# A change to a kernel

A Trainium2 kernel in raw Bass. Each change is traced through the code before it is run; then its result is given, and at the end why.

## The kernel

This version passes the check below. Parts that the changes do not touch are left out, as marked.

~~~python
import math
from contextlib import ExitStack
import concourse.bass as bass
from concourse import mybir
ALU = mybir.AluOpType
ACT = mybir.ActivationFunctionType
F32 = mybir.dt.float32
AX_X = mybir.AxisListType.X
P = 128
T = 4
BT = P * T
C = 128
NH = 8
HD = C // NH
NT = NH - 1
NC = 4
DEPTH = 3
E = 8
HID = 512
HC = HID // P
QKV = 3 * C
PROJ = QKV + E
GQ = 2 * T
ANGLES = dict(gamma=(0, 128), eta=(128, 112), theta=(240, 21), turn=(261, 8), twop=(269, 16), p=(285, 16), qw=(301, 4))
NANG = 305
TWO_PI = 2.0 * math.pi
PI_HI = 6.28125
PI_MID = 0.0019350051879882812
PI_LO = TWO_PI - PI_HI - PI_MID
ROUND = 1.5 * 2.0 ** 23
PI_IN = 3.1415925
class Blk:
    def __init__(self, pair, slot):
        self.pair, self.slot = pair, slot
        self.value = pair * 2 + slot
        self.number = self.value if type(pair) is int else None
    def plus(self, n):
        return Blk(self.pair + (self.slot + n) // 2, (self.slot + n) % 2)
    def older(self, n):
        return self.number is None or self.number >= n
    def exists(self, nblocks):
        return self.number is None or 0 <= self.number < nblocks
class Signal:
    def __init__(self, sem, per):
        self.sem, self.per = sem, per
    def value(self, k, n=None):
        return k.value * self.per + (self.per if n is None else n)
class SlotSignal:
# ... lines 49 to 52 left out
    def value(self, k):
        return k.pair * 16 + 16
def bc_mid(ap, n):
    return ap.unsqueeze(1).to_broadcast([ap.shape[0], n, ap.shape[1]])
def bc_last(ap, n):
    return ap.unsqueeze(2).to_broadcast([ap.shape[0], ap.shape[1], n])
def build(nc, query, W_qkv, b_qkv, W_out, b_out, quantum_weights, photonic_phases, entanglement_gates,
          superposition_logits, Wg, W1, b1, W2, b2, out):
    B, S, _ = query.shape
    NB = B * S // BT
    LOOP_FROM, LOOP_TO = 1, NB // 2 - 1
    x_dram = query.rearrange("b s c -> (b s) c")
    out_dram = out.rearrange("b s c -> (b s) c")
    with ExitStack() as ctx:
        def sb(name, shape):
            return ctx.enter_context(nc.sbuf_tensor(name, shape, F32))
        def psum(name, shape):
            return ctx.enter_context(nc.psum_tensor(name, shape, F32))
        def sem(name):
            return ctx.enter_context(nc.semaphore(name))
# ... lines 73 to 80 left out
        w2 = sb("w2", [P, E, HC, C])
# ... lines 82 to 157 left out
        measT = sb("measT", [P, BT])
        hid = sb("hid", [P, 2, HC, BT])
        wqkv_rows = hid[:, 0, 0, 0:QKV].rearrange("p (r c) -> p r c", r=3)
        wout_rows = hid[:, 0, 0, QKV:QKV + C]
        gated = sb("gated", [P, 2, T, C])
        yacc = sb("yacc", [P, 2, T, C])
        ps_h = psum("ps_h", [P, 2, 512])
        ps_y = psum("ps_y", [P, 2, 512])
        ps_proj = psum("ps_proj", [P, 2, 512])
        ps_t = psum("ps_t", [P, 512])
# ... lines 168 to 174 left out
        setup_psum = sem("setup_psum")
        setup_copied = sem("setup_copied")
        const_step = sem("const_step")
        angles_reduced = sem("angles_reduced")
# ... lines 179 to 187 left out
        xT_psum = signal("xT_psum")
        xnT_ready = signal("xnT_ready")
        proj_psum = signal("proj_psum", T)
        qkv_ready = signal("qkv_ready", T)
# ... lines 192 to 218 left out
        u_ready = signal("u_ready", 2 * T)
        hidden_psum = signal("hidden_psum", E * HC)
        hidden_ready = signal("hidden_ready", E * HC)
        expert_psum = signal("expert_psum", E)
        gated_ready = signal("gated_ready", E)
        y_added = signal("y_added", E)
        cwT_psum = signal("cwT_psum")
        cwT_ready = signal("cwT_ready")
        abs_ready = signal("abs_ready", T)
        sgn_ready = signal("sgn_ready", T)
        clip_ready = signal("clip_ready")
        mix_ready = signal("mix_ready", NC)
        msum_step = signal("msum_step", NC - 1)
        meas_ready = signal("meas_ready")
        mT_psum = signal("mT_psum")
        mT_ready = signal("mT_ready")
        o_psum = signal("o_psum")
        out_ready = signal("out_ready")
        stored = SlotSignal([sem("stored_0"), sem("stored_1")])
        block = ctx.enter_context(nc.Block())
        def run_steps(eng, step):
            for n in range(-1, 2 * LOOP_FROM):
                step(Blk(n // 2, n % 2))
            with eng.Fori(LOOP_FROM, LOOP_TO) as pair:
                for slot in range(2):
                    step(Blk(pair, slot))
            for n in range(2 * LOOP_TO, NB + 1):
                step(Blk(n // 2, n % 2))
        def ang_of(table, name):
            at, n = ANGLES[name]
            return table[:, at:at + n]
        def heads(ap):
            return ap.rearrange("p g (h d) -> p g h d", d=HD)
        @block.sync
        def _(sp):
            def load_x(k):
                if k.older(2):
                    sp.wait_ge(y_added.sem, y_added.value(k.plus(-2), 1))
                src = x_dram[bass.ds(k.value * BT, BT), :].rearrange("(t p) c -> p t c", p=P)
                sp.dma_start(x_sb[:, k.slot], src).then_inc(x_loaded.of(k), 16)
            def store(k):
                sp.wait_ge(out_ready.sem, out_ready.value(k))
                dst = out_dram[bass.ds(k.value * BT, BT), :].rearrange("(t p) c -> p t c", p=P)
                sp.dma_start(dst, yacc[:, k.slot]).then_inc(stored.of(k), 16)
            load_x(Blk(0, 0))
            sp.dma_start(wqkv_rows, W_qkv.rearrange("(r p) c -> p r c", p=P)).then_inc(weights_in, 16)
            sp.dma_start(wout_rows, W_out).then_inc(weights_in, 16)
            sp.dma_start(w_proj[:, QKV:PROJ], Wg).then_inc(weights_in, 16)
            flat = photonic_phases.rearrange("a b -> (a b)")
            diag = flat[0:(HD - 1) * (C + 1) + 1:C + 1]
            sp.dma_start(prow[:, 0:16], diag.unsqueeze(0), allow_slow_non_contiguous=True).then_inc(params_in, 16)
            sp.dma_start(prow[:, 16:112], entanglement_gates.rearrange("a b c -> (a b c)").unsqueeze(0)).then_inc(params_in, 16)
            sp.dma_start(prow[:, 112:116], quantum_weights[:, 0, 0].unsqueeze(0), allow_slow_non_contiguous=True).then_inc(params_in, 16)
            sp.dma_start(prow[:, 116:120], superposition_logits.unsqueeze(0)).then_inc(params_in, 16)
            sp.dma_start(b_proj[:, 0:QKV], b_qkv.unsqueeze(0)).then_inc(small_in, 16)
            sp.dma_start(b1_rows[:], b1.rearrange("e (c p) -> (e c) p", p=P)).then_inc(small_in, 16)
            sp.dma_start(b_rows[0:E, :], b2).then_inc(small_in, 16)
            sp.dma_start(b_rows[E:E + 1, :], b_out.unsqueeze(0)).then_inc(small_in, 16)
            sp.dma_start(w1[:], W1.rearrange("e c h -> c e h")).then_inc(experts_in, 16)
            sp.dma_start(w2[:], W2.rearrange("e (c p) n -> p e c n", p=P)).then_inc(experts_in, 16)
            def step(k):
                if k.plus(1).exists(NB) and not (k.number is not None and k.number < 0):
                    load_x(k.plus(1))
                if k.plus(-2).exists(NB):
                    store(k.plus(-2))
            run_steps(sp, step)
            store(Blk((NB - 1) // 2, (NB - 1) % 2))
            for last in (NB - 2, NB - 1):
                sp.wait_ge(stored.of(Blk(last // 2, last % 2)), stored.value(Blk(last // 2, last % 2)))
        @block.tensor
        def _(pe):
            pe.wait_ge(ident_made, 2)
            pe.wait_ge(weights_in, 48)
            for r in range(3):
                last = nc.tensor.transpose(ps_h[:, 0, r * P:(r + 1) * P], wqkv_rows[:, r, :], ident[:])
            last = nc.tensor.transpose(ps_h[:, 0, 3 * P:4 * P], wout_rows, ident[:])
            last.then_inc(setup_psum, 1)
            pe.wait_ge(params_in, 64)
            pe.wait_ge(ones_made, 1)
            nc.tensor.matmul(ps_y[:, 0, 0:120], ones[0:1, :], prow[:], start=True, stop=True).then_inc(setup_psum, 1)
            pe.wait_ge(small_in, 64)
            nc.tensor.transpose(ps_y[:, 1, 0:E * HC], b1_rows[:], ident[0:E * HC, 0:E * HC]).then_inc(setup_psum, 1)
            def hidden(k, e):
                if e == 0:
                    pe.wait_ge(xnT_ready.sem, xnT_ready.value(k))
                    if k.number == 0:
                        pe.wait_ge(experts_in, 32)
                        pe.wait_ge(setup_copied, 3)
                for c in range(HC):
                    n = e * HC + c
                    if n >= 2:
                        pe.wait_ge(hidden_ready.sem, hidden_ready.value(k, n - 1))
                    elif k.older(1):
                        pe.wait_ge(hidden_ready.sem, hidden_ready.value(k.plus(-1), E * HC + n - 1))
                    nc.tensor.matmul(ps_h[:, n % 2, :], w1[:, e, c * P:(c + 1) * P], xnT[:, k.slot, :],
                                     start=True, stop=True).then_inc(hidden_psum.sem, 1)
            def expert_out(k, e):
                if e >= 2:
                    pe.wait_ge(gated_ready.sem, gated_ready.value(k, e - 1))
                elif k.older(1):
                    pe.wait_ge(gated_ready.sem, gated_ready.value(k.plus(-1), E + e - 1))
                elif e == 0:
                    pe.wait_ge(setup_copied, 4)
                pe.wait_ge(hidden_ready.sem, hidden_ready.value(k, (e + 1) * HC))
                for t in range(T):
                    for c in range(HC):
                        last = nc.tensor.matmul(ps_y[:, e % 2, t * P:(t + 1) * P], hid[:, e % 2, c, t * P:(t + 1) * P],
                                                w2[:, e, c, :], start=(c == 0), stop=(c == HC - 1))
                last.then_inc(expert_psum.sem, 1)
            def turn_x(k):
                pe.wait_ge(xn_ready.sem, xn_ready.value(k))
                if k.older(2):
                    pe.wait_ge(cwT_ready.sem, cwT_ready.value(k.plus(-2)))
                for t in range(T):
                    last = nc.tensor.transpose(ps_t[:, t * P:(t + 1) * P], xn[:, t, :], ident[:])
                last.then_inc(xT_psum.sem, 1)
            def project(k):
                pe.wait_ge(xnT_ready.sem, xnT_ready.value(k))
                if k.number == 0:
                    pe.wait_ge(setup_copied, 3)
                    pe.wait_ge(small_in, 64)
                for t in range(T):
                    if t >= 2:
                        pe.wait_ge(sq_ready.sem, sq_ready.value(k, t - 1))
                    elif k.older(1):
                        pe.wait_ge(sq_ready.sem, sq_ready.value(k.plus(-1), T + t - 1))
                    nc.tensor.matmul(ps_proj[:, t % 2, 0:PROJ], xnT[:, k.slot, t * P:(t + 1) * P], w_proj[:],
                                     start=True, stop=False)
                    nc.tensor.matmul(ps_proj[:, t % 2, 0:PROJ], ones[0:1, :], b_proj[:],
                                     start=False, stop=True).then_inc(proj_psum.sem, 1)
            def turn_cw(k):
                pe.wait_ge(cw_ready.sem, cw_ready.value(k))
                if k.older(1):
                    pe.wait_ge(mT_ready.sem, mT_ready.value(k.plus(-1)))
                else:
                    pe.wait_ge(xnT_ready.sem, xnT_ready.value(k.plus(1)))
                for t in range(T):
                    last = nc.tensor.transpose(ps_t[0:E + 1, t * P:(t + 1) * P], cw[:, k.slot, t, :], ident[:])
                last.then_inc(cwT_psum.sem, 1)
            def turn_m(k):
                pe.wait_ge(meas_ready.sem, meas_ready.value(k))
                if k.plus(2).exists(NB):
                    pe.wait_ge(xnT_ready.sem, xnT_ready.value(k.plus(2)))
                else:
                    pe.wait_ge(cwT_ready.sem, cwT_ready.value(k))
                for t in range(T):
                    last = nc.tensor.transpose(ps_t[:, t * P:(t + 1) * P], meas[:, t, :], ident[:])
                last.then_inc(mT_psum.sem, 1)
            def project_out(k):
                pe.wait_ge(mT_ready.sem, mT_ready.value(k))
                pe.wait_ge(cwT_ready.sem, cwT_ready.value(k))
                if k.older(1):
                    pe.wait_ge(out_ready.sem, out_ready.value(k.plus(-1)))
                for t in range(T):
                    cols = slice(t * P, (t + 1) * P)
                    nc.tensor.matmul(ps_o[:, cols], measT[:, cols], w_outT[:], start=True, stop=False)
                    last = nc.tensor.matmul(ps_o[:, cols], cwT[:, k.slot, cols], b_rows[:], start=False, stop=True)
                last.then_inc(o_psum.sem, 1)
            def step(k):
                n, o = k.plus(1), k.plus(-1)
                front, main, tail = n.exists(NB), k.exists(NB), o.exists(NB)
                if main:
                    hidden(k, 0)
                if front:
                    turn_x(n)
                if main:
                    hidden(k, 1)
                    expert_out(k, 0)
                if front:
                    project(n)
                if main:
                    hidden(k, 2)
                    expert_out(k, 1)
                if tail:
                    turn_m(o)
                if main:
                    hidden(k, 3)
                    expert_out(k, 2)
                if tail:
                    project_out(o)
                if main:
                    turn_cw(k)
                    for e in range(4, E):
                        hidden(k, e)
                        expert_out(k, e - 1)
                    expert_out(k, E - 1)
            run_steps(pe, step)
        @block.scalar
        def _(act):
            act.wait_ge(setup_psum, 1)
            act.activation(w_proj[:, 0:QKV], ps_h[:, 0, 0:QKV], ACT.Copy).then_inc(setup_copied, 1)
            act.activation(w_outT[:], ps_h[:, 0, QKV:QKV + C], ACT.Copy).then_inc(setup_copied, 1)
            act.wait_ge(setup_psum, 2)
            act.activation(par[:], ps_y[:, 0, 0:120], ACT.Copy).then_inc(setup_copied, 1)
            act.wait_ge(setup_psum, 3)
            act.activation(b1_cols[:], ps_y[:, 1, 0:E * HC], ACT.Copy).then_inc(setup_copied, 1)
            act.wait_ge(angles_reduced, 1)
            act.activation(sin_t[:], rem[:], ACT.Sin).then_inc(const_act, 1)
            act.activation(kk[:], rem[:], ACT.Abs).then_inc(const_act, 1)
            act.wait_ge(angles_folded, 1)
            act.activation(cos_t[:], kk[:], ACT.Sin).then_inc(const_act, 1)
            act.wait_ge(logits_shifted, 1)
            act.activation(sup_tmp[:, 4:8], sup_tmp[:, 0:4], ACT.Exp).then_inc(const_act, 1)
            def ln_sd(k):
                act.wait_ge(ln_step.sem, ln_step.value(k, T + 6))
                if k.older(1):
                    act.wait_ge(ln_step.sem, ln_step.value(k.plus(-1)))
                if k.number == 0:
                    act.wait_ge(consts_ready, 1)
                act.activation(sd[:], moments[:, 2], ACT.Sqrt, bias=eps_ln[:, 0:1], scale=1.0 / C).then_inc(sd_ready.sem, 1)
            def copy_xT(k):
                act.wait_ge(xT_psum.sem, xT_psum.value(k))
                if k.older(2):
                    o = k.plus(-2)
                    act.wait_ge(hidden_psum.sem, hidden_psum.value(o))
                act.activation(xnT[:, k.slot, :], ps_t[:], ACT.Copy).then_inc(xnT_ready.sem, 1)
            def copy_proj(k):
                if k.older(1):
                    o = k.plus(-1)
                    act.wait_ge(v_ready.sem, v_ready.value(o))
                    act.wait_ge(a0_ready.sem, a0_ready.value(o))
                    act.wait_ge(router_step.sem, router_step.value(o, 6))
                    act.wait_ge(ss_step.sem, ss_step.value(o, 1))
                    act.wait_ge(depth1.sem, depth1.value(o))
                for t in range(T):
                    act.wait_ge(proj_psum.sem, proj_psum.value(k, t + 1))
                    act.activation(qkv[:, t, :], ps_proj[:, t % 2, 0:PROJ], ACT.Copy).then_inc(qkv_ready.sem, 1)
                    act.activation(sq[:, t, :], ps_proj[:, t % 2, 0:QKV], ACT.Square).then_inc(sq_ready.sem, 1)
            def norm_sqrt(k):
                act.wait_ge(ss_step.sem, ss_step.value(k))
                if k.older(1):
                    act.wait_ge(rnorm_step.sem, rnorm_step.value(k.plus(-1), 1))
                act.activation(norm[:], ss[:, 1, :], ACT.Sqrt).then_inc(norm_ready.sem, 1)
            def control0(k):
                act.wait_ge(a0_ready.sem, a0_ready.value(k))
                if k.older(1):
                    act.wait_ge(depth2.sem, depth2.value(k.plus(-1), 3))
                act.activation(sqx[:], a0[:, :, 0:NT * HD], ACT.Square).then_inc(ctrl0_ready.sem, 1)
            def control1(k):
                act.wait_ge(depth0.sem, depth0.value(k))
                act.activation(sqx[:], x1[:, :, 0:NT * HD], ACT.Square).then_inc(sq1_ready.sem, 1)
                act.activation(sqy[:], y1[:, :, 0:NT * HD], ACT.Square).then_inc(sq1_ready.sem, 1)
                act.activation(x2[:, :, NT * HD:C], x1[:, :, NT * HD:C], ACT.Copy).then_inc(sq1_ready.sem, 1)
                act.activation(y2[:, :, NT * HD:C], y1[:, :, NT * HD:C], ACT.Copy).then_inc(sq1_ready.sem, 1)
            def control2(k):
                act.wait_ge(depth1.sem, depth1.value(k))
                if k.older(2):
                    act.wait_ge(pat_ready.sem, pat_ready.value(k.plus(-2)))
                act.activation(sqx[:], x1[:, :, 0:NT * HD], ACT.Square).then_inc(sq2_ready.sem, 1)
                act.activation(sqy[:], y1[:, :, 0:NT * HD], ACT.Square).then_inc(sq2_ready.sem, 1)
                act.activation(fx[:, k.slot, :, NT * HD:C], x1[:, :, NT * HD:C], ACT.Copy).then_inc(sq2_ready.sem, 1)
                act.activation(fy[:, k.slot, :, NT * HD:C], y1[:, :, NT * HD:C], ACT.Copy).then_inc(sq2_ready.sem, 1)
            def router_softmax(k):
                act.wait_ge(router_diff.sem, router_diff.value(k))
                if k.older(1):
                    act.wait_ge(cw_ready.sem, cw_ready.value(k.plus(-1)))
                act.activation(r_one[:, 3, :], r_one[:, 2, :], ACT.Exp).then_inc(router_exp.sem, 1)
            def score_exp(k):
                act.wait_ge(below_step.sem, below_step.value(k))
                if k.older(1):
                    act.wait_ge(wprod_ready.sem, wprod_ready.value(k.plus(-1)))
                for c in range(NC):
                    act.activation(expo[:, :, c, :], below[:], ACT.Exp,
                                   scale=gain[:, c:c + 1]).then_inc(exp_ready.sem, 1)
            def amplitude(k):
                act.wait_ge(probs_step.sem, probs_step.value(k))
                act.activation(expo[:], expo[:], ACT.Sqrt, bias=eps_amp[:, 0:1]).then_inc(amp_ready.sem, 1)
            def abs_sign(k, t):
                act.wait_ge(u_ready.sem, u_ready.value(k, 2 * (t + 1)))
                if k.older(1):
                    act.wait_ge(msum_step.sem, msum_step.value(k.plus(-1)))
                act.activation(u_sgn[:, t], u[:, t], ACT.Sign, bias=tiny[:, 0:1]).then_inc(sgn_ready.sem, 1)
                act.wait_ge(sgn_ready.sem, sgn_ready.value(k, t + 1))
                act.activation(u[:, t], u[:, t], ACT.Abs).then_inc(abs_ready.sem, 1)
            def gelu(k, e):
                for c in range(HC):
                    n = e * HC + c
                    act.wait_ge(hidden_psum.sem, hidden_psum.value(k, n + 1))
                    if c == 0:
                        if e >= 2:
                            act.wait_ge(expert_psum.sem, expert_psum.value(k, e - 1))
                        elif k.older(1):
                            act.wait_ge(expert_psum.sem, expert_psum.value(k.plus(-1), E + e - 1))
                    act.activation(hid[:, e % 2, c, :], ps_h[:, n % 2, :], ACT.Gelu,
                                   bias=b1_cols[:, n:n + 1]).then_inc(hidden_ready.sem, 1)
            def gate(k, e):
                act.wait_ge(expert_psum.sem, expert_psum.value(k, e + 1))
                if e == 0:
                    act.wait_ge(cw_ready.sem, cw_ready.value(k))
                if e >= 2:
                    act.wait_ge(y_added.sem, y_added.value(k, e - 1))
                elif k.older(1):
                    act.wait_ge(y_added.sem, y_added.value(k.plus(-1), E + e - 1))
                for t in range(T):
                    last = act.activation(gated[:, e % 2, t, :], ps_y[:, e % 2, t * P:(t + 1) * P], ACT.Copy,
                                          scale=cw[:, k.slot, t, e:e + 1])
                last.then_inc(gated_ready.sem, 1)
            def copy_cwT(k):
                act.wait_ge(cwT_psum.sem, cwT_psum.value(k))
                if k.older(2):
                    act.wait_ge(o_psum.sem, o_psum.value(k.plus(-2)))
                act.activation(cwT[:, k.slot, :], ps_t[0:E + 1, :], ACT.Copy).then_inc(cwT_ready.sem, 1)
            def copy_mT(k):
                act.wait_ge(mT_psum.sem, mT_psum.value(k))
                if k.older(1):
                    act.wait_ge(o_psum.sem, o_psum.value(k.plus(-1)))
                act.activation(measT[:], ps_t[:], ACT.Copy).then_inc(mT_ready.sem, 1)
            def step(k):
                n, o = k.plus(1), k.plus(-1)
                front, main, tail = n.exists(NB), k.exists(NB), o.exists(NB)
                if front:
                    ln_sd(n)
                if main:
                    gelu(k, 0)
                if front:
                    copy_xT(n)
                if main:
                    gelu(k, 1)
                if front:
                    copy_proj(n)
                    norm_sqrt(n)
                    control0(n)
                    router_softmax(n)
                if main:
                    gelu(k, 2)
                    gate(k, 0)
                if tail:
                    copy_mT(o)
                if main:
                    gate(k, 1)
                    gelu(k, 3)
                    gate(k, 2)
                    copy_cwT(k)
                if front:
                    control1(n)
                if main:
                    score_exp(k)
                    gelu(k, 4)
                    gate(k, 3)
                    amplitude(k)
                    gelu(k, 5)
                    gate(k, 4)
                if front:
                    control2(n)
                if main:
                    abs_sign(k, 0)
                    gelu(k, 6)
                    gate(k, 5)
                    abs_sign(k, 1)
                    gelu(k, 7)
                    gate(k, 6)
                    gate(k, 7)
                    abs_sign(k, 2)
                    abs_sign(k, 3)
            run_steps(act, step)
        @block.gpsimd
        def _(pool):
            pool.memset(ident[:], 0.0).then_inc(ident_made, 1)
            pool.memset(ones[:], 1.0).then_inc(ones_made, 1)
            pool.wait_ge(ident_made, 1)
            pool.affine_select(out=ident[:], in_=ident[:], compare_op=ALU.not_equal, fill=1.0, base=0,
                               pattern=[[-1, P]], channel_multiplier=1).then_inc(ident_made, 1)
            def tt(out_, a, b, op, sig):
                pool.tensor_tensor(out_, a, b, op).then_inc(sig.sem, 1)
            def const_hd(ap):
                return bc_mid(ap, GQ)
            def const_h(ap):
                n = ap.shape[1]
                return ap.unsqueeze(1).unsqueeze(3).to_broadcast([P, GQ, n, HD])
            low, high = slice(0, NT * HD), slice(HD, C)
            def entangle0(k):
                if k.number == 0:
                    pool.wait_ge(entangle_consts, 1)
                pool.wait_ge(ctrl0_ready.sem, ctrl0_ready.value(k))
# ... lines 593 to 634 left out
            def add_expert(k, e):
                pool.wait_ge(gated_ready.sem, gated_ready.value(k, e + 1))
                if e == 0 and k.older(2):
                    pool.wait_ge(stored.of(k), stored.value(k.plus(-2)))
                if e > 0:
# ... lines 640 to 642 left out
            def sum_circuits(k):
                if k.older(1):
                    pool.wait_ge(meas_ready.sem, meas_ready.value(k.plus(-1)))
                for c in range(1, NC):
# ... lines 647 to 650 left out
            def step(k):
                n, o = k.plus(1), k.plus(-1)
                front, main, tail = n.exists(NB), k.exists(NB), o.exists(NB)
                if tail:
                    sum_circuits(o)
                if front:
                    entangle0(n)
                if main:
                    add_expert(k, 0)
                    add_expert(k, 1)
                    add_expert(k, 2)
                if front:
                    entangle1(n)
                if main:
                    add_expert(k, 3)
                    add_expert(k, 4)
                if front:
                    entangle2(n)
                if main:
                    for e in range(5, E):
                        add_expert(k, e)
            run_steps(pool, step)
        @block.vector
        def _(dve):
            steps = [0]
            def const(ins, named=None):
                if named is None:
                    steps[0] += 1
                    ins.then_inc(const_step, 1)
# ... lines 680 to 690 left out
            const(dve.memset(b_proj[:, QKV:PROJ], 0.0), consts_ready)
            dve.wait_ge(setup_copied, 3)
            phases = par[:, 0:HD]
            gates = par[:, 16:112].rearrange("p (a h c) -> p a h c", a=DEPTH, h=NH)
            halves = half[:].rearrange("p (a h c) -> p a h c", a=DEPTH, h=NH)
            const(dve.tensor_scalar(half[:], par[:, 16:112], 0.5, None, ALU.mult))
            const(dve.tensor_copy(psi[:, 1:NH], halves[:, 1, 0:NT, 1]))
            const(dve.tensor_copy(psi[:, 0:1], halves[:, 0, 0:1, 1]))
# ... lines 699 to 708 left out
            const(dve.tensor_tensor(ang_of(ang, "turn"), fr1[:], fr2[:], ALU.subtract))
            const(dve.tensor_scalar(ang_of(ang, "twop"), phases, 2.0, None, ALU.mult))
            const(dve.tensor_copy(ang_of(ang, "p"), phases))
            const(dve.tensor_copy(ang_of(ang, "qw"), par[:, 112:116]))
            const(dve.tensor_scalar(kk[:], ang[:], 1.0 / TWO_PI, ROUND, ALU.mult, ALU.add))
            const(dve.tensor_scalar(kk[:], kk[:], ROUND, None, ALU.subtract))
            const(dve.scalar_tensor_tensor(rem[:], kk[:], -PI_HI, ang[:], ALU.mult, ALU.add))
            const(dve.scalar_tensor_tensor(rem[:], kk[:], -PI_MID, rem[:], ALU.mult, ALU.add))
# ... lines 717 to 720 left out
            const(dve.tensor_reduce(ratio[:, 0, 0:1], par[:, 116:120], AX_X, ALU.max))
            const(dve.tensor_scalar(sup_tmp[:, 0:4], par[:, 116:120], ratio[:, 0, 0:1], None, ALU.subtract),
                  logits_shifted)
            dve.wait_ge(const_act, 4)
# ... lines 725 to 742 left out
            def tt(out_, a, b, op, sig):
                dve.tensor_tensor(out_, a, b, op).then_inc(sig.sem, 1)
            def layer_norm(k):
                dve.wait_ge(x_loaded.of(k), x_loaded.value(k))
                for t in range(T):
                    dve.bn_stats(stats[:, t, :], x_sb[:, k.slot, t, :]).then_inc(ln_step.sem, 1)
                dve.wait_ge(ln_step.sem, ln_step.value(k, T))
                tt(moments[:, 0], stats[:, :, 1], stats[:, :, 4], ALU.add, ln_step)
                tt(moments[:, 1], stats[:, :, 1], stats[:, :, 4], ALU.subtract, ln_step)
                tt(moments[:, 2], stats[:, :, 2], stats[:, :, 5], ALU.add, ln_step)
                dve.wait_ge(ln_step.sem, ln_step.value(k, T + 3))
                dve.scalar_tensor_tensor(moments[:, 1], moments[:, 1], C / 4.0, moments[:, 1],
                                         ALU.mult, ALU.mult).then_inc(ln_step.sem, 1)
                dve.tensor_scalar(moments[:, 0], moments[:, 0], 0.5, None, ALU.mult).then_inc(ln_step.sem, 1)
                dve.wait_ge(ln_step.sem, ln_step.value(k, T + 4))
                tt(moments[:, 2], moments[:, 1], moments[:, 2], ALU.add, ln_step)
                dve.wait_ge(sd_ready.sem, sd_ready.value(k))
                dve.reciprocal(rstd[:], sd[:]).then_inc(ln_step.sem, 1)
                dve.wait_ge(ln_step.sem, ln_step.value(k))
                if k.older(1):
                    dve.wait_ge(xT_psum.sem, xT_psum.value(k.plus(-1)))
                for t in range(T):
                    dve.tensor_scalar(xn[:, t, :], x_sb[:, k.slot, t, :], moments[:, 0, t:t + 1], rstd[:, t:t + 1],
                                      ALU.subtract, ALU.mult).then_inc(xn_ready.sem, 1)
            def norm_squares(k):
                dve.wait_ge(sq_ready.sem, sq_ready.value(k))
                dve.tensor_reduce(ss[:, 0, :], sq.rearrange("p t (g d) -> p (t g) d", d=HD), AX_X,
                                  ALU.add).then_inc(ss_step.sem, 1)
                dve.wait_ge(ss_step.sem, ss_step.value(k, 1))
                dve.tensor_scalar(ss[:, 1, :], ss[:, 0, :], 1e-24, None, ALU.max).then_inc(ss_step.sem, 1)
            def normalise(k):
                dve.wait_ge(norm_ready.sem, norm_ready.value(k))
                dve.tensor_scalar(rnorm[:], norm[:], 1e-12, None, ALU.max).then_inc(rnorm_step.sem, 1)
                dve.wait_ge(rnorm_step.sem, rnorm_step.value(k, 1))
                dve.reciprocal(rnorm[:], rnorm[:]).then_inc(rnorm_step.sem, 1)
                dve.wait_ge(rnorm_step.sem, rnorm_step.value(k))
                if k.older(1):
                    dve.wait_ge(depth0.sem, depth0.value(k.plus(-1)))
                rn = rnorm[:].rearrange("p (t g) -> p t g", t=T)
                tt(a0[:].rearrange("p (t q) (h d) -> p t (q h) d", t=T, d=HD),
                   qkv[:, :, 0:2 * C].rearrange("p t (g d) -> p t g d", d=HD),
                   rn[:, :, 0:2 * NH].unsqueeze(3).to_broadcast([P, T, 2 * NH, HD]), ALU.mult, a0_ready)
                tt(vT[:, k.slot].rearrange("p t d j -> p t j d"),
                   qkv[:, :, 2 * C:QKV].rearrange("p t (g d) -> p t g d", d=HD),
                   rn[:, :, 2 * NH:3 * NH].unsqueeze(3).to_broadcast([P, T, NH, HD]), ALU.mult, v_ready)
            def value_phase(k):
                dve.wait_ge(v_ready.sem, v_ready.value(k))
                dve.tensor_reduce(vsum[:], vT[:, k.slot], AX_X, ALU.add).then_inc(phase_step.sem, 1)
                dve.wait_ge(phase_step.sem, phase_step.value(k, 1))
                dve.tensor_scalar(f_tmp[:, 0], vsum[:], 0.0, None, ALU.is_gt).then_inc(phase_step.sem, 1)
                dve.scalar_tensor_tensor(f_tmp[:, 2], vsum[:], 0.0, bc_mid(ang_of(cos_t, "p"), T),
                                         ALU.is_equal, ALU.mult).then_inc(phase_step.sem, 1)
                dve.wait_ge(phase_step.sem, phase_step.value(k, 2))
                dve.scalar_tensor_tensor(f_tmp[:, 1], vsum[:], 0.0, f_tmp[:, 0],
                                         ALU.is_lt, ALU.subtract).then_inc(phase_step.sem, 1)
                dve.wait_ge(phase_step.sem, phase_step.value(k, 4))
                tt(f_tmp[:, 1], f_tmp[:, 1], bc_mid(ang_of(cos_t, "twop"), T), ALU.mult, phase_step)
                dve.wait_ge(phase_step.sem, phase_step.value(k))
                tt(phase[:, k.slot], f_tmp[:, 2], f_tmp[:, 1], ALU.subtract, phase_ready)
            def route(k):
                done = [0]
                def link(ins):
                    done[0] += 1
                    ins.then_inc(router_step.sem, 1)
                    dve.wait_ge(router_step.sem, router_step.value(k, done[0]))
                def wide(ap):
                    return bc_last(ap, E)
                dve.wait_ge(qkv_ready.sem, qkv_ready.value(k))
                s = qkv[:, :, QKV:PROJ]
                order = bc_mid(rank[:], T)
                best, second, first_at, second_at = (r_one[:, n, :] for n in (0, 4, 1, 5))
                is_first, is_second, rest, tmp = (r_tmp[:, n] for n in range(4))
                link(dve.tensor_reduce(best, s, AX_X, ALU.max))
                link(dve.tensor_tensor(tmp, s, wide(best), ALU.is_equal))
                link(dve.tensor_tensor(tmp, tmp, order, ALU.mult))
                link(dve.tensor_reduce(first_at, tmp, AX_X, ALU.max))
                link(dve.tensor_tensor(is_first, tmp, wide(first_at), ALU.is_equal))
                link(dve.scalar_tensor_tensor(rest, is_first, -3e38, s, ALU.mult, ALU.add))
                link(dve.tensor_reduce(second, rest, AX_X, ALU.max))
                dve.tensor_tensor(r_one[:, 2, :], second, best, ALU.subtract).then_inc(router_diff.sem, 1)
                link(dve.tensor_tensor(tmp, rest, wide(second), ALU.is_equal))
                link(dve.tensor_tensor(tmp, tmp, order, ALU.mult))
                link(dve.tensor_reduce(second_at, tmp, AX_X, ALU.max))
                link(dve.tensor_tensor(is_second, tmp, wide(second_at), ALU.is_equal))
            def route_weights(k):
                done = [11]
                def link(ins):
                    done[0] += 1
                    ins.then_inc(router_step.sem, 1)
                    dve.wait_ge(router_step.sem, router_step.value(k, done[0]))
                dve.wait_ge(router_exp.sem, router_exp.value(k))
                if k.older(2):
                    dve.wait_ge(gated_ready.sem, gated_ready.value(k.plus(-2)))
                    dve.wait_ge(cwT_psum.sem, cwT_psum.value(k.plus(-2)))
                w_one, w_two = r_one[:, 7, :], r_one[:, 6, :]
                link(dve.tensor_scalar(w_two, r_one[:, 3, :], 1.0, None, ALU.add))
                link(dve.reciprocal(w_one, w_two))
                link(dve.tensor_tensor(w_two, r_one[:, 3, :], w_one, ALU.mult))
                link(dve.tensor_tensor(r_tmp[:, 2], r_tmp[:, 0], bc_last(w_one, E), ALU.mult))
                link(dve.tensor_tensor(r_tmp[:, 3], r_tmp[:, 1], bc_last(w_two, E), ALU.mult))
                tt(cw[:, k.slot, :, 0:E], r_tmp[:, 2], r_tmp[:, 3], ALU.add, cw_ready)
            def mix_parts(k):
                dve.wait_ge(depth2.sem, depth2.value(k))
                dve.wait_ge(sq2_ready.sem, sq2_ready.value(k))
                vx = fx[:, k.slot].rearrange("p (t q) c -> p t q c", t=T)
                vy = fy[:, k.slot].rearrange("p (t q) c -> p t q c", t=T)
                tt(qsum[:], vx[:, :, 0, :], vy[:, :, 0, :], ALU.add, mixed_ready)
                tt(kdif[:], vy[:, :, 1, :], vx[:, :, 1, :], ALU.subtract, mixed_ready)
            UNITS = [[(0, 0), (0, 1)], [(1, 0), (1, 1)], [(0, 2), (1, 2)], [(2, 0), (2, 1)], [(3, 0), (3, 1)],
                     [(2, 2), (3, 2)]]
            def pattern_products(k, m):
                if m == 0:
                    dve.wait_ge(mixed_ready.sem, mixed_ready.value(k))
                if m >= 2:
                    dve.wait_ge(pat_ready.sem, pat_ready.value(k, m - 1))
                for n, (t, kind) in enumerate(UNITS[m]):
                    q, kq = ((fx[:, k.slot, 2 * t, :], fx[:, k.slot, 2 * t + 1, :]),
                             (fy[:, k.slot, 2 * t, :], fy[:, k.slot, 2 * t + 1, :]),
                             (qsum[:, t, :], kdif[:, t, :]))[kind]
                    dst = prod[:, m % 2, n * 1024:(n + 1) * 1024].rearrange("p (i j d) -> p i j d", i=NH, j=NH)
                    tt(dst, q.rearrange("p (i d) -> p i d", d=HD).unsqueeze(2).to_broadcast([P, NH, NH, HD]),
                       kq.rearrange("p (j d) -> p j d", d=HD).unsqueeze(1).to_broadcast([P, NH, NH, HD]),
                       ALU.mult, prod_ready)
            def pattern_sums(k, m):
                dve.wait_ge(prod_ready.sem, prod_ready.value(k, 2 * (m + 1)))
                (t, kind), (t2, _) = UNITS[m]
                dst = pat[:, t, 0:2, :] if t == t2 else pat[:, t:t2 + 1, 2, :]
                dve.tensor_reduce(dst, prod[:, m % 2, :].rearrange("p (n g d) -> p n g d", n=2, d=HD), AX_X,
                                  ALU.add).then_inc(pat_ready.sem, 1)
# ... lines 872 to 890 left out
            def probabilities(k):
                dve.wait_ge(exp_ready.sem, exp_ready.value(k))
                rows = expo[:].rearrange("p t c (i j) -> p (t c i) j", j=NH)
                dve.tensor_reduce(zsum[:], rows, AX_X, ALU.add).then_inc(probs_step.sem, 1)
                dve.wait_ge(probs_step.sem, probs_step.value(k, 1))
                dve.reciprocal(rz[:], zsum[:]).then_inc(probs_step.sem, 1)
                dve.wait_ge(probs_step.sem, probs_step.value(k, 2))
                tt(rows, rows, bc_last(rz[:], NH), ALU.mult, probs_step)
            def weighted_products(k, m):
                t, c = m // 2, 2 * (m % 2)
                if m == 0:
                    dve.wait_ge(amp_ready.sem, amp_ready.value(k))
                if m >= 2:
                    dve.wait_ge(u_ready.sem, u_ready.value(k, m - 1))
                w = expo[:, t, c:c + 2, :].rearrange("p c (i j) -> p (c i) j", j=NH)
                tt(prod[:, m % 2, :].rearrange("p (g d j) -> p g d j", d=HD, j=NH),
                   w.unsqueeze(2).to_broadcast([P, 2 * NH, HD, NH]),
                   vT[:, k.slot, t].unsqueeze(1).to_broadcast([P, 2 * NH, HD, NH]), ALU.mult, wprod_ready)
            def weighted_sums(k, m):
                t, c = m // 2, 2 * (m % 2)
                dve.wait_ge(wprod_ready.sem, wprod_ready.value(k, m + 1))
                dve.tensor_reduce(u[:, t, c:c + 2, :].rearrange("p c e -> p (c e)"),
                                  prod[:, m % 2, :].rearrange("p (g j) -> p g j", j=NH), AX_X,
                                  ALU.add).then_inc(u_ready.sem, 1)
            def clip_and_mix(k):
                dve.wait_ge(abs_ready.sem, abs_ready.value(k))
                dve.wait_ge(sgn_ready.sem, sgn_ready.value(k))
                dve.tensor_scalar(u[:], u[:], 1e-6, 1.0, ALU.max, ALU.min).then_inc(clip_ready.sem, 1)
                dve.wait_ge(clip_ready.sem, clip_ready.value(k))
                for c in range(NC):
                    dve.scalar_tensor_tensor(u_sgn[:, :, c, :], u[:, :, c, :], sup[:, c:c + 1], u_sgn[:, :, c, :],
                                             ALU.mult, ALU.mult).then_inc(mix_ready.sem, 1)
            def measure(k):
                dve.wait_ge(msum_step.sem, msum_step.value(k))
                if k.older(1):
                    dve.wait_ge(mT_psum.sem, mT_psum.value(k.plus(-1)))
                tt(meas[:].rearrange("p t (i d) -> p t i d", d=HD), msum[:].rearrange("p t (i d) -> p t i d", d=HD),
                   phase[:, k.slot].unsqueeze(2).to_broadcast([P, T, NH, HD]), ALU.mult, meas_ready)
            def add_out(k):
                dve.wait_ge(o_psum.sem, o_psum.value(k))
                dve.wait_ge(y_added.sem, y_added.value(k))
                tt(yacc[:, k.slot], ps_o[:].rearrange("p (t c) -> p t c", t=T), yacc[:, k.slot], ALU.add, out_ready)
            def step(k):
                n, o = k.plus(1), k.plus(-1)
                front, main, tail = n.exists(NB), k.exists(NB), o.exists(NB)
                if tail:
                    clip_and_mix(o)
                if front:
                    layer_norm(n)
                if main:
                    mix_parts(k)
                    pattern_products(k, 0)
                    pattern_products(k, 1)
                    pattern_sums(k, 0)
                if tail:
                    measure(o)
                if front:
                    norm_squares(n)
                if main:
                    pattern_products(k, 2)
                    pattern_sums(k, 1)
                    pattern_products(k, 3)
                    pattern_sums(k, 2)
                if front:
                    normalise(n)
                    route(n)
                    value_phase(n)
                if main:
                    pattern_products(k, 4)
                    pattern_sums(k, 3)
                    pattern_products(k, 5)
                    pattern_sums(k, 4)
                    pattern_sums(k, 5)
                    pattern_power(k)
                if tail:
                    add_out(o)
                if front:
                    route_weights(n)
                if main:
                    probabilities(k)
                    weighted_products(k, 0)
                    for m in range(1, 2 * T):
                        weighted_products(k, m)
                        weighted_sums(k, m - 1)
                    weighted_sums(k, 2 * T - 1)
            run_steps(dve, step)
_INS = ["query", "W_qkv", "b_qkv", "W_out", "b_out", "quantum_weights", "photonic_phases", "entanglement_gates",
        "superposition_logits"]
_FFN = ["Wg", "W1", "b1", "W2", "b2"]
def kernel(**inputs):
    import numpy as _np
    import concourse.bacc as _bacc
    from concourse import mybir as _mybir
    from concourse.bass_utils import run_bass_kernel_spmd as _run
    nc = _bacc.Bacc("TRN2", target_bir_lowering=False, num_devices=1)
    arrays, args = {}, []
    for name in ["L0_attn_" + n for n in _INS] + ["L0_ffn_" + n for n in _FFN]:
        a = _np.ascontiguousarray(inputs[name])
        arrays[f"in_{name}_dram"] = a
        args.append(nc.dram_tensor(f"in_{name}_dram", a.shape, _mybir.dt.from_np(a.dtype), kind="ExternalInput").ap())
    shape = inputs["L0_attn_query"].shape
    args.append(nc.dram_tensor("out_0_dram", shape, _mybir.dt.float32, kind="ExternalOutput").ap())
# ... lines 993 to 996 left out
~~~

## The check

Each version is built for the chip and then run in the instruction-level simulator with its race detector on. The run must end, and the outputs must be finite and agree with the reference within bounds. A version can fail by a data race, a semaphore race, a deadlock, NaN or inf, wrong values, a read of memory that it has not written, or a refusal by the build. The simulator fills memory that was never written with NaN and refuses most reads of bytes that still belong to an earlier tile.

## Change 1, to the kernel above

~~~diff
--- before.py
+++ after.py
@@ -237,7 +237,7 @@
         stored = SlotSignal([sem("stored_0"), sem("stored_1")])
         block = ctx.enter_context(nc.Block())
         def run_steps(eng, step):
-            for n in range(-1, 2 * LOOP_FROM):
+            for n in range(-2, 2 * LOOP_FROM):
                 step(Blk(n // 2, n % 2))
             with eng.Fori(LOOP_FROM, LOOP_TO) as pair:
                 for slot in range(2):
@@ -277,8 +277,8 @@
             sp.dma_start(w1[:], W1.rearrange("e c h -> c e h")).then_inc(experts_in, 16)
             sp.dma_start(w2[:], W2.rearrange("e (c p) n -> p e c n", p=P)).then_inc(experts_in, 16)
             def step(k):
-                if k.plus(1).exists(NB) and not (k.number is not None and k.number < 0):
-                    load_x(k.plus(1))
+                if k.plus(2).exists(NB) and not (k.number is not None and k.number < -1):
+                    load_x(k.plus(2))
                 if k.plus(-2).exists(NB):
                     store(k.plus(-2))
             run_steps(sp, step)
@@ -298,7 +298,7 @@
             nc.tensor.matmul(ps_y[:, 0, 0:120], ones[0:1, :], prow[:], start=True, stop=True).then_inc(setup_psum, 1)
             pe.wait_ge(small_in, 64)
             nc.tensor.transpose(ps_y[:, 1, 0:E * HC], b1_rows[:], ident[0:E * HC, 0:E * HC]).then_inc(setup_psum, 1)
-            def hidden(k, e):
+            def experts(k, e):
                 if e == 0:
                     pe.wait_ge(xnT_ready.sem, xnT_ready.value(k))
                     if k.number == 0:
@@ -312,23 +312,28 @@
                         pe.wait_ge(hidden_ready.sem, hidden_ready.value(k.plus(-1), E * HC + n - 1))
                     nc.tensor.matmul(ps_h[:, n % 2, :], w1[:, e, c * P:(c + 1) * P], xnT[:, k.slot, :],
                                      start=True, stop=True).then_inc(hidden_psum.sem, 1)
-            def expert_out(k, e):
-                if e >= 2:
-                    pe.wait_ge(gated_ready.sem, gated_ready.value(k, e - 1))
-                elif k.older(1):
-                    pe.wait_ge(gated_ready.sem, gated_ready.value(k.plus(-1), E + e - 1))
-                elif e == 0:
-                    pe.wait_ge(setup_copied, 4)
-                pe.wait_ge(hidden_ready.sem, hidden_ready.value(k, (e + 1) * HC))
-                for t in range(T):
-                    for c in range(HC):
-                        last = nc.tensor.matmul(ps_y[:, e % 2, t * P:(t + 1) * P], hid[:, e % 2, c, t * P:(t + 1) * P],
-                                                w2[:, e, c, :], start=(c == 0), stop=(c == HC - 1))
-                last.then_inc(expert_psum.sem, 1)
+                    if e > 0:
+                        expert_out(k, e - 1, c)
+            def expert_out(k, e, t):
+                if t == 0:
+                    if e >= 2:
+                        pe.wait_ge(gated_ready.sem, gated_ready.value(k, e - 1))
+                    elif k.older(1):
+                        pe.wait_ge(gated_ready.sem, gated_ready.value(k.plus(-1), E + e - 1))
+                    elif e == 0:
+                        pe.wait_ge(setup_copied, 4)
+                    pe.wait_ge(hidden_ready.sem, hidden_ready.value(k, (e + 1) * HC))
+                for c in range(HC):
+                    last = nc.tensor.matmul(ps_y[:, e % 2, t * P:(t + 1) * P], hid[:, e % 2, c, t * P:(t + 1) * P],
+                                            w2[:, e, c, :], start=(c == 0), stop=(c == HC - 1))
+                if t == T - 1:
+                    last.then_inc(expert_psum.sem, 1)
             def turn_x(k):
                 pe.wait_ge(xn_ready.sem, xn_ready.value(k))
                 if k.older(2):
                     pe.wait_ge(cwT_ready.sem, cwT_ready.value(k.plus(-2)))
+                elif k.older(1):
+                    pe.wait_ge(xnT_ready.sem, xnT_ready.value(k.plus(-1)))
                 for t in range(T):
                     last = nc.tensor.transpose(ps_t[:, t * P:(t + 1) * P], xn[:, t, :], ident[:])
                 last.then_inc(xT_psum.sem, 1)
@@ -375,33 +380,28 @@
                     last = nc.tensor.matmul(ps_o[:, cols], cwT[:, k.slot, cols], b_rows[:], start=False, stop=True)
                 last.then_inc(o_psum.sem, 1)
             def step(k):
-                n, o = k.plus(1), k.plus(-1)
+                n, o, far = k.plus(1), k.plus(-1), k.plus(2)
                 front, main, tail = n.exists(NB), k.exists(NB), o.exists(NB)
-                if main:
-                    hidden(k, 0)
-                if front:
-                    turn_x(n)
-                if main:
-                    hidden(k, 1)
-                    expert_out(k, 0)
                 if front:
                     project(n)
                 if main:
-                    hidden(k, 2)
-                    expert_out(k, 1)
+                    experts(k, 0)
+                    experts(k, 1)
                 if tail:
                     turn_m(o)
                 if main:
-                    hidden(k, 3)
-                    expert_out(k, 2)
+                    experts(k, 2)
                 if tail:
                     project_out(o)
                 if main:
+                    experts(k, 3)
                     turn_cw(k)
                     for e in range(4, E):
-                        hidden(k, e)
-                        expert_out(k, e - 1)
-                    expert_out(k, E - 1)
+                        experts(k, e)
+                    for t in range(T):
+                        expert_out(k, E - 1, t)
+                if far.exists(NB):
+                    turn_x(far)
             run_steps(pe, step)
         @block.scalar
         def _(act):
@@ -524,51 +524,53 @@
                     act.wait_ge(o_psum.sem, o_psum.value(k.plus(-1)))
                 act.activation(measT[:], ps_t[:], ACT.Copy).then_inc(mT_ready.sem, 1)
             def step(k):
-                n, o = k.plus(1), k.plus(-1)
+                n, o, far = k.plus(1), k.plus(-1), k.plus(2)
                 front, main, tail = n.exists(NB), k.exists(NB), o.exists(NB)
-                if front:
-                    ln_sd(n)
-                if main:
-                    gelu(k, 0)
-                if front:
-                    copy_xT(n)
-                if main:
-                    gelu(k, 1)
                 if front:
                     copy_proj(n)
                     norm_sqrt(n)
+                if main:
+                    gelu(k, 0)
+                if front:
                     control0(n)
                     router_softmax(n)
                 if main:
-                    gelu(k, 2)
+                    gelu(k, 1)
                     gate(k, 0)
                 if tail:
                     copy_mT(o)
                 if main:
+                    gelu(k, 2)
                     gate(k, 1)
                     gelu(k, 3)
                     gate(k, 2)
+                if front:
+                    control1(n)
+                if main:
                     copy_cwT(k)
-                if front:
-                    control1(n)
-                if main:
                     score_exp(k)
                     gelu(k, 4)
                     gate(k, 3)
                     amplitude(k)
                     gelu(k, 5)
                     gate(k, 4)
-                if front:
-                    control2(n)
-                if main:
                     abs_sign(k, 0)
+                if far.exists(NB):
+                    ln_sd(far)
+                if main:
                     gelu(k, 6)
                     gate(k, 5)
                     abs_sign(k, 1)
+                if front:
+                    control2(n)
+                if main:
                     gelu(k, 7)
                     gate(k, 6)
+                    abs_sign(k, 2)
                     gate(k, 7)
-                    abs_sign(k, 2)
+                if far.exists(NB):
+                    copy_xT(far)
+                if main:
                     abs_sign(k, 3)
             run_steps(act, step)
         @block.gpsimd
@@ -931,30 +933,32 @@
                 dve.wait_ge(y_added.sem, y_added.value(k))
                 tt(yacc[:, k.slot], ps_o[:].rearrange("p (t c) -> p t c", t=T), yacc[:, k.slot], ALU.add, out_ready)
             def step(k):
-                n, o = k.plus(1), k.plus(-1)
+                n, o, far = k.plus(1), k.plus(-1), k.plus(2)
                 front, main, tail = n.exists(NB), k.exists(NB), o.exists(NB)
                 if tail:
                     clip_and_mix(o)
-                if front:
-                    layer_norm(n)
                 if main:
                     mix_parts(k)
                     pattern_products(k, 0)
                     pattern_products(k, 1)
+                if front:
+                    norm_squares(n)
+                if main:
                     pattern_sums(k, 0)
+                if front:
+                    normalise(n)
                 if tail:
                     measure(o)
                 if front:
-                    norm_squares(n)
+                    route(n)
                 if main:
                     pattern_products(k, 2)
                     pattern_sums(k, 1)
                     pattern_products(k, 3)
                     pattern_sums(k, 2)
                 if front:
-                    normalise(n)
-                    route(n)
                     value_phase(n)
+                    route_weights(n)
                 if main:
                     pattern_products(k, 4)
                     pattern_sums(k, 3)
@@ -964,15 +968,17 @@
                     pattern_power(k)
                 if tail:
                     add_out(o)
-                if front:
-                    route_weights(n)
                 if main:
                     probabilities(k)
                     weighted_products(k, 0)
                     for m in range(1, 2 * T):
                         weighted_products(k, m)
                         weighted_sums(k, m - 1)
+                        if m == 3 and far.exists(NB):
+                            layer_norm(far)
                     weighted_sums(k, 2 * T - 1)
+                elif far.exists(NB):
+                    layer_norm(far)
             run_steps(dve, step)
 _INS = ["query", "W_qkv", "b_qkv", "W_out", "b_out", "quantum_weights", "photonic_phases", "entanglement_gates",
         "superposition_logits"]
~~~

### Trace

1. The hunks in order:
 - `run_steps`: first trip moves from -1 to -2.
 - sync `step`: loads `k.plus(2)` instead of `k.plus(1)` into `x_sb[:, slot]`, guard `< -1`; `store(k.plus(-2))` stays after it.
 - tensor: `hidden` becomes `experts`, with `expert_out(k, e - 1, c)` between the hidden matmuls (`ps_h`, `ps_y`, `hid`, `expert_psum`).
 - `turn_x`: gains a wait on `xnT_ready` of k-1 for block 1 (`ps_t`).
 - tensor `step`: `project(n)` first, `turn_x(far)` last.
 - scalar `step`: `copy_proj` and `norm_sqrt` earlier; `ln_sd(far)` and `copy_xT(far)` late.
 - vector `step`: `layer_norm(far)` after `m == 3`, or alone where main is false; `norm_squares`, `normalise`, `route`, `route_weights` earlier.

2. Trip bounds. `Blk(n // 2, n % 2)` at n=-2 gives pair -1, slot 0, value -2; only far=0 exists. At n=-1, n=0 and far=1 exist. In the loop the last block is 2*(NB//2 - 1) - 1 = NB-3, so far is at most NB-1. The epilogue has far=NB and above, which `exists` rejects. Every block is normalised once.

3. Loads at the start. `load_x(Blk(0, 0))` is issued before the steps. Step -2 is excluded by `k.number < -1`. Step -1 loads block 1, step 0 loads 2, step 1 loads 3, step 2 loads 4. No block is loaded twice.

4. Waits of the loads. `load_x(k)` has `sp.wait_ge(y_added.sem, y_added.value(k.plus(-2), 1))`. `y_added` has E = 8 per block.
 - Step 0, block 2: waits for 0*8+1 = 1, the first expert of block 0.
 - Step 1, block 3: waits for 9, the first expert of block 1.
 - Step 2, block 4: waits for 17, the first expert of block 2.
 The load in step k now depends on work of block k itself; before, it depended on block k-1.

5. Question: can the pool reach 17? Blocks 0 and 1 supply 16. The next increment is `add_expert(k, 0)` for k=2. Its printed lines include `if e == 0 and k.older(2): pool.wait_ge(stored.of(k), stored.value(k.plus(-2)))`. For block 2 this is slot 0, and `value` of block 0 is 0*16+16 = 16. The pool therefore needs the store of block 0 to finish before it can add the first expert of block 2. The add itself is in left-out lines, but the wait stands ahead of it.

6. Who stores block 0? Only sync's `store(k.plus(-2))`. Step 0 gives -2 and step 1 gives -1, both rejected. Step 2 gives block 0, and in that step it is written after `load_x(k.plus(2))`, which is block 4 with its wait for 17. The sync stream is a single program, and a wait holds its issuing sequencer before later dispatch; the Trainium skill's DMA page says that waits happen on the issuing sequencer. The store of block 0 cannot be issued while that wait is open.

7. The circle at step 2:
 - sync: waits `y_added` >= 17, with `store(0)` behind it.
 - pool: waits `stored_0` >= 16, with the 17th increment behind it.
 No other engine raises either semaphore in the printed code. The counts `y_added` = 16 and `stored_0` = 0 cannot move. `stored_0` receives nothing from `load_x`, which increments `x_loaded`.

8. In the version before, step 2 did `load_x(3)` with the wait for 9 and then `store(0)`. The 9th increment is block 1's, which has no `stored` wait because `k.older(2)` is false. A middle trip k waited for `y_added` of k-1, whose `stored` wait is for k-3, stored in step k-1. That chain was acyclic; the new one closes in every trip k >= 2.

9. Does trip 2 issue a load at all? Within `Fori(LOOP_FROM, LOOP_TO)` the pair is not an int, so `exists` is true and `number is None` lets the load through. The circle needs one loop trip, so LOOP_TO > 1 and NB >= 6 for even NB. NB is not printed. With NB = 4 the loop's range would be empty and block 4 would not exist; a kernel built around a loop over pairs makes that unlikely.

10. `ps_t` order on the tensor queue is turn_m(k-1), turn_cw(k), turn_x(k+2). `turn_cw(k)` waits `mT_ready` of k-1, `turn_x(k+2)` waits `cwT_ready` of k, and `turn_m(k)` waits `xnT_ready` of k+2. Block 1 has the new `elif` on `xnT_ready` of block 0, and block 0 is first. Each overwrite follows its copy.

11. The interleaved experts. `expert_out(k, e-1, 0)` waits `hidden_ready.value(k, e * HC)`, all four gelus of e-1. Gelu of `e >= 2` waits `expert_psum.value(k, e - 1)`, so `hid[:, e % 2]` is read out by expert e-2 first. The increment comes only at `t == T - 1`. For e=3, `expert_out(k, 2, 0)` needs gate 0, which scalar issues after gelu 1. For e=4, `expert_out(k, 3, 0)` needs gate 1, issued before gelu 3. No circle appears here.

12. `layer_norm(far)` after m=3 waits for `sd_ready`. Scalar reaches `ln_sd(far)` behind `abs_sign(k, 0)`, which needs `u_ready` 2; sums 0, 1 and 2 are issued by then. `x_sb` of far needs its load, the one that never comes for block 4. `copy_xT(far)` waits for `hidden_psum` of k in full, so `xnT[:, slot]` is free.

13. Before the stall, steps -2 to 1 meet ordered accesses at the places traced. `turn_x(1)` waits on `xnT_ready` of block 0, and `project(0)` waits for setup copies and `small_in`. No earlier failure was seen. Left-out lines in `entangle*`, `pattern_power`, `sum_circuits` are not judged.

14. Weighing: the circle between `load_x(4)`, `add_expert(2, 0)` and `store(0)` holds on every schedule once NB exceeds 4, and no race or wrong value was found ahead of it. The forecast is a deadlock at step 2, the only reservation being the unprinted NB.

Verdict before the run: it deadlocks (chance of passing: 4 in 100).

### Result

The version deadlocked.

~~~text
DeadlockException: Deadlock detected!
simulate(): machine quiescent with 31 timeline(s) still parked — deadlock:
  core 0 I-2502: parked on SemWait { wait: SyncWait { sync_type: semaphore, id: 156, ant_name: Some("y_added"), wait_mode: sem_ge_reg, wait_value: None, wait_reg: Some("Activation_tmp_2442") }, receive_overhead_ns: 8 }
  core 0 I-3651: parked on SemWait { wait: SyncWait { sync_type: semaphore, id: 169, ant_name: Some("stored_0"), wait_mode: sem_ge_reg, wait_value: None, wait_reg: Some("Pool_tmp_3648") }, receive_overhead_ns: 35 }
  core 0 I-4837: parked on SemWait { wait: SyncWait { sync_type: semaphore, id: 147, ant_name: Some("exp_ready"), wait_mode: sem_ge_reg, wait_value: None, wait_reg: Some("DVE_tmp_4616") }, receive_overhead_ns: 7 }
  core 0 I-5533: parked on SemWait { wait: SyncWait { sync_type: semaphore, id: 156, ant_name: Some("y_added"), wait_mode: sem_ge_reg, wait_value: None, wait_reg: Some("SP_tmp_80") }, receive_overhead_ns: 0 }
  core 0 I-889: parked on SemWait { wait: SyncWait { sync_type: semaphore, id: 153, ant_name: Some("hidden_ready"), wait_mode: sem_ge_reg, wait_value: None, wait_reg: Some("PE_tmp_886") }, receive_overhead_ns: 29 }
[cut]
~~~

## Trying a fix

Steps 4 to 7 found it: the SP line parked on `y_added` is `load_x(k.plus(2))`, and the Pool line parked on `stored_0` is `add_expert`. The store must precede that load; swapping the two keeps the earlier prefetch and its guarding wait.

~~~diff
--- before.py
+++ after.py
@@ -278,8 +278,8 @@
             sp.dma_start(w2[:], W2.rearrange("e (c p) n -> p e c n", p=P)).then_inc(experts_in, 16)
             def step(k):
+                if k.plus(-2).exists(NB):
+                    store(k.plus(-2))
                 if k.plus(2).exists(NB) and not (k.number is not None and k.number < -1):
                     load_x(k.plus(2))
-                if k.plus(-2).exists(NB):
-                    store(k.plus(-2))
             run_steps(sp, step)
             store(Blk((NB - 1) // 2, (NB - 1) % 2))
~~~

`store(k-2)` waits only for `out_ready` of k-2, which the vector stream raises in step k-1, so the pool gets its `stored` count before the load waits for `y_added`. Counts and buffers stay as they were. The remaining risk is a fault that the stall hid in later trips, such as a wait in the left-out lines of `entangle*` or `pattern_power`; the printed orders of the five streams show no further circle. Chance of passing: 90 in 100.

The patched version passed the check.

The pass confirms the circle: the same loads, stores and waits run through once the store goes first. The patch cures it. It gives up only the load's place ahead of the store, which could not work: for k >= 2 the first increment of `y_added` for block k already needs the store of block k-2, so the load gains no new order. The sync queue now issues its loads and stores in the order that it had before change 1 (load 3, store 0, load 4, store 1), so "keeps the earlier prefetch" claimed too much; what stays of the change is in the tensor, scalar and vector streams. The store is only issued before the load waits: its `stored` count may arrive while that wait is open. The passing run met no fault in the left-out lines that the forecast left open; the patched version was not run on a chip.

## Why change 1 failed

The rule comes from the code: a wait must not stand ahead, on one queue, of an instruction that its own increment needs. Before the change, the load waited for a block's first expert, and the store that this addition needed was already issued or not required. A chip would hang too (not run): these are plain semaphore waits, and the Trainium skill's DMA page puts them on the issuing sequencer before dispatch.

The trace in hindsight. The forecast was right, by the right cause: steps 5 to 7 decided it, and step 8 rightly explained why the earlier order was safe. Its last words, "every trip k >= 2", reach too far: the trips from NB-2 on issue no load, so no circle closes there.

Step 9 left NB open; the deadlock itself fits only a block 4 that exists, so NB exceeds 4. Steps 5 and 7 rest partly on left-out lines of `add_expert`, where the increment stands; the printed `stored` wait and the message support them. Step 13 left the hidden functions unjudged; the patched version passed with them unchanged.

To carry over. When an instruction with a wait, such as a prefetch, is moved ahead of others on its queue, find who makes the increment that it waits for, and check that the waits ahead of that increment do not need an instruction issued later on the same queue, such as a store.
